# A change to a kernel

A Trainium2 kernel in Tile for eight cores. Each change is traced through the code before it is run; then its result is given, and at the end why.

## The inputs

From the reference program:

~~~python
kernel_name = 'mk_vit_tower_d1_tok_img512_r4_93eed6'
~~~

The reference program's inputs, by name, type and shape, before any split over the cores:

~~~text
x: bfloat16 [16, 3, 96, 96]
L0_tok_w: bfloat16 [128, 768]
L0_tok_b: bfloat16 [128]
L0_attn_w_q_u: bfloat16 [128, 512]
L0_attn_w_k_u: bfloat16 [128, 512]
L0_attn_w_v_u: bfloat16 [128, 512]
L0_attn_w_q_c: bfloat16 [128, 512]
L0_attn_w_k_c: bfloat16 [128, 512]
L0_attn_w_v_c: bfloat16 [128, 512]
L0_attn_w_out: bfloat16 [512, 128]
L0_ffn_Wg: bfloat16 [128, 8]
L0_ffn_W1: bfloat16 [8, 128, 512]
L0_ffn_b1: bfloat16 [8, 512]
L0_ffn_W2: bfloat16 [8, 512, 128]
L0_ffn_b2: bfloat16 [8, 128]
~~~

## The kernel

This version passes the check below.

~~~python
import concourse.bass as bass
from concourse import mybir
BF = mybir.dt.bfloat16
F32 = mybir.dt.float32
U32 = mybir.dt.uint32
ACT = mybir.ActivationFunctionType
ALU = mybir.AluOpType
AX = mybir.AxisListType
NEG = -1.0e30
EPS = 1e-5
EPS_HI = 0.0179443359375
EPS_LO = -5.5789947509765625e-05
def input_shard_spec():
    return {"x": (("core_a", "core_b", "hbm"), None, None, None)}
def kernel(tc, ins, outs):
    nc = tc.nc
    with (
        tc.sbuf_pool(name="sb", bufs=1) as sb,
        tc.psum_pool(name="ps", bufs=1) as ps,
        tc.manual_schedule(),
    ):
        _body(tc, nc, ins, outs, sb, ps)
def _body(tc, nc, ins, outs, sb, ps):
    x = ins["x"]
    out = outs[0]
    PE, DVE, AC, PL, SP = nc.tensor, nc.vector, nc.scalar, nc.gpsimd, nc.sync
    def f2(t):
        return t.rearrange("p a b -> p (a b)")
    def S(name, shape, dt=BF):
        return sb.tile(shape, dt, name=name)
    def P(name, shape, bank, dt=F32):
        return ps.tile(shape, dt, name=name, offset=bank * 2048)
    def mm(o, l, r, start, stop):
        PE.matmul(o, l, r, start=start, stop=stop, skip_group_check=True)
    w_sb = S("w_sb", [128, 784])
    x_sb = S("x_sb", [64, 12, 96])
    SP.dma_start(out=w_sb[:, 0:768], in_=ins["L0_tok_w"][:, :])
    xv = x[:, :, :, :].rearrange("b c (hp ph) w -> c b ph hp w", ph=16)
    ones1 = S("ones1", [128, 128])
    DVE.memset(ones1[:], 1.0)
    DVE.memset(x_sb[32:64].rearrange("p a b -> p (a b)").bitcast(U32), 0x3F803F80)
    def load_x(e, c, b):
        e.dma_start(out=x_sb[16 * c:16 * c + 16, 6 * b:6 * b + 6, :], in_=xv[c, b])
    load_x(AC, 0, 0)
    load_x(SP, 1, 0)
    load_x(AC, 2, 0)
    load_x(SP, 1, 1)
    load_x(AC, 2, 1)
    AC.preload_act_table_set("natural_log_exp_and_others")
    wts = {}
    for nme in ["k_u", "q_u", "v_u", "q_c", "k_c", "v_c"]:
        wts[nme] = S("w" + nme, [128, 512])
        SP.dma_start(out=wts[nme][:], in_=ins["L0_attn_w_" + nme][:, :])
    wo = S("wo", [128, 4, 128])
    SP.dma_start(out=wo[:], in_=ins["L0_attn_w_out"][:, :].rearrange("(c p) e -> p c e", p=128))
    w1 = S("w1", [128, 8, 512])
    w2 = S("w2", [128, 32, 128])
    w1v = ins["L0_ffn_W1"][:, :, :].rearrange("e d f -> d e f")
    w2v = ins["L0_ffn_W2"][:, :, :].rearrange("e (fb f) d -> f (e fb) d", f=128)
    for hlf in range(2):
        SP.dma_start(out=w1[:, 4 * hlf:4 * hlf + 4, :], in_=w1v[:, 4 * hlf:4 * hlf + 4, :])
    for hlf in range(2):
        SP.dma_start(out=w2[:, 16 * hlf:16 * hlf + 16, :], in_=w2v[:, 16 * hlf:16 * hlf + 16, :])
    ident = S("ident", [128, 128])
    cmat = S("cmat", [128, 129])
    onesm = S("onesm", [128, 128])
    zero1 = S("zero1", [128, 1])
    maskc = S("maskc", [128, 4, 36])
    masks = S("masks", [128, 4, 36])
    maska = S("maska", [128, 36])
    maskr = S("maskr", [128, 36])
    a_bd = S("a_bd", [128, 8, 128])
    p_bd = S("p_bd", [128, 8, 72])
    vT = S("vT", [128, 4, 2, 64])
    sq = S("sq", [128, 2, 64])
    b1t = S("b1t", [128, 128])
    b2t = S("b2t", [128, 128])
    two72 = S("two72", [128, 72])
    sel = S("sel", [128, 32, 144])
    epst = S("epst", [128, 1], F32)
    wg = S("wg", [128, 8])
    mhalf = S("mhalf", [72, 1], F32)
    PL.memset(mhalf[:], -0.5)
    DVE.memset(zero1[:], 0.0)
    DVE.memset(w_sb[:, 768:784], 0.0)
    DVE.memset(cmat[:, 128:129], 1.0 / 128)
    DVE.memset(epst[:], EPS)
    DVE.memset(onesm[:], 1.0 / 128)
    DVE.memset(sq[:], 0.0)
    PL.affine_select(
        out=ident[:], in_=ones1[:], pattern=[[-1, 128]], compare_op=ALU.is_equal,
        fill=0.0, base=0, channel_multiplier=1,
    )
    PL.dma_start(out=w_sb[:, 768:769], in_=ins["L0_tok_b"][:].unsqueeze(1))
    load_x(PL, 0, 1)
    DVE.tensor_scalar(cmat[:, 0:128], ident[:], 1.0 / 128, None, ALU.subtract)
    mrs = S("mrs", [128, 72])
    epsr = S("epsr", [128, 1])
    DVE.memset(mrs[:], 0.0)
    DVE.memset(epsr[:], 0.0)
    DVE.memset(epsr[0:1], EPS_HI)
    DVE.memset(epsr[32:33], EPS_LO)
    DVE.memset(a_bd[:], 0.0)
    DVE.memset(p_bd[:], 0.0)
    DVE.memset(vT[:], 0.0)
    for im in range(2):
        sl = slice(64 * im, 64 * im + 64)
        PL.affine_select(
            out=masks[sl], in_=zero1[sl].unsqueeze(1).broadcast_to([64, 4, 36]),
            pattern=[[0, 4], [-1, 36]], compare_op=ALU.is_gt, fill=NEG, base=0, channel_multiplier=1,
        )
    for im in range(2):
        sl = slice(64 * im, 64 * im + 64)
        PL.affine_select(
            out=maska[sl], in_=ones1[sl, 0:36], pattern=[[1, 36]], compare_op=ALU.is_ge,
            fill=0.0, base=0, channel_multiplier=-1,
        )
    for im in range(2):
        sl = slice(64 * im, 64 * im + 64)
        PL.affine_select(
            out=maskc[sl], in_=zero1[sl].unsqueeze(1).broadcast_to([64, 4, 36]),
            pattern=[[0, 4], [-1, 36]], compare_op=ALU.is_ge, fill=NEG, base=0, channel_multiplier=1,
        )
    PL.memset(b1t[:], 0.0)
    PL.memset(b2t[:], 0.0)
    PL.memset(two72[:], 2.0)
    PL.dma_start(out=wg[:], in_=ins["L0_ffn_Wg"][:, :])
    PL.dma_start(out=b1t[0:32, :], in_=ins["L0_ffn_b1"][:, :].rearrange("e (fb f) -> (e fb) f", f=128))
    PL.dma_start(out=b2t[0:8, :], in_=ins["L0_ffn_b2"][:, :])
    ndum = [0]
    def warm(n, bank):
        dm = P(f"dm{ndum[0]}", [128, 128], bank)
        ndum[0] += 1
        for _ in range(n):
            mm(dm[:], ones1[:], ones1[:], True, True)
    warm(20, 7)
    wT = S("wT", [64, 16, 129])
    wview = w_sb[:, :].rearrange("e (m q) -> e q m", q=16)
    qord = list(range(2, 16)) + [0, 1]
    g0 = 0
    for g, gn in enumerate([3, 3, 3, 3, 2, 2]):
        qs = qord[g0:g0 + gn]
        g0 += gn
        pw = P(f"pwT{g}", [64, 3, 129], g)
        for j, q in enumerate(qs):
            mm(pw[0:49, j, :], wview[:, q], cmat[:], True, True)
        dst = wT[0:49, qs[0]:qs[0] + len(qs), :]
        if g % 2 == 0:
            DVE.tensor_copy(dst, pw[0:49, 0:len(qs)])
        else:
            AC.copy(dst, pw[0:49, 0:len(qs)])
    xq = x_sb[:, :, :].rearrange("p bh (wp q) -> p q (bh wp)", q=16)
    hT = P("hT", [128, 72], 6)
    for i, q in enumerate(qord):
        mm(hT[:], wT[0:49, q, 0:128], xq[0:49, q], i == 0, i == 15)
    hc = S("hc", [128, 72])
    sqv = sq[:, :, 0:36]
    AC.activation(sqv, hT[:].rearrange("p (a b) -> p a b", a=2), ACT.Square)
    DVE.tensor_copy(hc[:], hT[:])
    hlo = S("hlo", [128, 72])
    DVE.tensor_tensor(hlo[:], hT[:], hc[:], ALU.subtract)
    warm(7, 7)
    pj = {}
    def proj(nme, bank):
        pt = P("p" + nme, [128, 4, 72], bank)
        for blk in range(4):
            mm(pt[:, blk, :], wts[nme][:, 128 * blk:128 * blk + 128], hc[:], True, True)
        pj[nme] = pt
    varp = P("varp", [128, 73], 4)
    mm(varp[:, 0:72], onesm[:], sqv, True, True)
    mm(varp[:, 72:73], sq[:].rearrange("p a b -> p (a b)"), onesm[:, 0:1], True, True)
    proj("k_u", 0)
    proj("q_u", 2)
    proj("v_u", 1)
    proj("q_c", 5)
    proj("k_c", 6)
    lnv = S("lnv", [128, 73], F32)
    rst = S("rst", [128, 73], F32)
    AC.activation(lnv[:], varp[:], ACT.Ln, bias=epst[:])
    AC.activation(rst[:], lnv[:], ACT.Exp, scale=-0.5)
    rcol = rst[:, 72:73]
    qk = {n: S("s" + n, [128, 4, 72]) for n in ["k_u", "q_u", "v_u", "q_c", "k_c"]}
    rb = rst[:, 0:72].unsqueeze(1).broadcast_to([128, 4, 72])
    DVE.tensor_scalar(qk["k_u"][:], pj["k_u"][:], 1.0 / 16, None, ALU.mult)
    DVE.tensor_tensor(qk["q_u"][:], pj["q_u"][:], rb, ALU.mult)
    AC.copy(qk["v_u"][:], pj["v_u"][:])
    AC.preload_act_table_set("exp_and_others")
    PL.tensor_scalar(maskr[:], maska[:], rcol, None, ALU.mult)
    wos = S("wos", [128, 4], F32)
    womn = S("womn", [128, 4])
    wt64 = S("wt64", [128, 4, 64], F32)
    wt32 = S("wt32", [128, 4, 32], F32)
    PL.tensor_tensor(wt64[:], wo[:, :, 0:64], wo[:, :, 64:128], ALU.add)
    PL.tensor_tensor(wt32[:], wt64[:, :, 0:32], wt64[:, :, 32:64], ALU.add)
    PL.tensor_copy(sel[:], ident[:, 0:32].unsqueeze(2).broadcast_to([128, 32, 144]))
    DVE.tensor_tensor(qk["q_c"][:], pj["q_c"][:], rb, ALU.mult)
    DVE.tensor_tensor(qk["k_c"][:], pj["k_c"][:], rb, ALU.mult)
    wgc = S("wgc", [128, 8])
    wgp = P("wgp", [128, 8], 3)
    mm(wgp[:], cmat[:, 0:128], wg[:], True, True)
    DVE.tensor_copy(wgc[:], wgp[:])
    def scores(p, hp, lname, rname, start):
        for hh in range(4):
            for im in range(2):
                mm(
                    p[64 * im:64 * im + 36, 36 * hh:36 * hh + 36],
                    qk[lname][64 * hp:64 * hp + 64, hh, 36 * im:36 * im + 36],
                    qk[rname][64 * hp:64 * hp + 64, hh, 36 * im:36 * im + 36],
                    start, True,
                )
    sg = P("sg", [128, 2, 512], 0)
    for hp in range(2):
        mm(sg[:, hp, 0:144], ident[:], f2(masks[:]), True, False)
    for hp in range(2):
        scores(sg[:, hp, :], hp, "k_u", "q_u", False)
    aps = []
    for hp, bank in ((0, 2), (1, 4)):
        a = P(f"ap{hp}", [128, 144], bank)
        scores(a, hp, "v_u", "q_c", True)
        aps.append(a)
    th = S("th", [128, 2, 4, 36])
    for hp in range(2):
        AC.activation(f2(th[:, hp]), sg[:, hp, 0:144], ACT.Tanh, scale=rcol)
    for hp in range(2):
        for im in range(2):
            sl = slice(64 * im, 64 * im + 36)
            DVE.tensor_tensor(
                a_bd[sl, 4 * hp:4 * hp + 4, 64 * im:64 * im + 36],
                aps[hp][sl].rearrange("p (b c) -> p b c", b=4),
                maskr[sl].unsqueeze(1).broadcast_to([36, 4, 36]),
                ALU.mult,
            )
    wog = S("wog", [128, 4, 9])
    DVE.tensor_reduce(wos[:], wt32[:], AX.X, ALU.add)
    DVE.tensor_scalar(womn[:], wos[:], -1.0 / 128, None, ALU.mult)
    DVE.tensor_scalar(wog[:, :, 8], wos[:], 1.0 / 128, None, ALU.mult)
    scp = []
    def causal(hp, bank):
        p = P(f"sc{hp}", [128, 144], bank)
        scp.append(p)
        mm(p[:], ident[:], f2(maskc[:]), True, False)
        scores(p, hp, "q_c", "k_c", False)
    causal(0, 6)
    wotp = P("wotp", [128, 4, 128], 7)
    for hh in range(4):
        mm(wotp[:, hh, :], wo[:, hh, :], ident[:], True, True)
    proj("v_c", 3)
    sus = []
    for hp, bank in ((0, 5), (1, 4)):
        su = P(f"su{hp}", [128, 4, 36], bank)
        for hh in range(4):
            mm(su[:, hh, :], a_bd[:, 4 * hp + hh, :], ones1[:, 0:36], True, False)
            mm(su[:, hh, :], a_bd[:, 4 * hp + hh, :], th[:, hp, hh, :], False, True)
        sus.append(su)
    causal(1, 2)
    t2 = S("t2", [128, 2, 144], F32)
    for hp in range(2):
        AC.activation(t2[:, hp], f2(sus[hp][:]), ACT.Tanh, scale=1.0 / 32)
    AC.copy(vT[:, :, :, 0:36], pj["v_c"][:].rearrange("p a (b c) -> p a b c", b=2))
    woT = S("woT", [128, 4, 128])
    AC.copy(woT[:], wotp[:])
    warm(4, 1)
    vw = S("vw", [128, 8, 128])
    vwps = []
    def vhead(hp, hh):
        return vT[64 * hp:64 * hp + 64, hh].rearrange("p a b -> p (a b)")
    def vout(hp):
        vwp = P(f"vwp{hp}", [128, 4, 128], hp)
        vwps.append(vwp)
        for hh in range(4):
            sl = slice(64 * hp, 64 * hp + 64)
            mm(vwp[:, hh, :], vhead(hp, hh), wo[sl, hh, :], True, False)
            mm(vwp[:, hh, :], vhead(hp, hh), womn[sl, hh:hh + 1].broadcast_to([64, 128]), False, True)
    vout(0)
    wgq = P("wgq", [128, 4, 8], 4)
    for hh in range(4):
        mm(wgq[:, hh, :], woT[:, hh, :], wgc[:], True, True)
    vout(1)
    mrp = P("mrp", [1, 72], 3)
    for i, q in enumerate(qord):
        mm(mrp[:], wT[0:49, q, 128:129], xq[0:49, q], i == 0, i == 15)
    AC.activation(vw[:, 0:4], vwps[0][:], ACT.Copy, scale=rcol)
    vwg = S("vwg", [128, 8, 9])
    u = S("u", [128, 2, 144], F32)
    z = S("z", [128, 2, 144], F32)
    m = S("m", [128, 2, 4], F32)
    d = S("d", [128, 2, 4, 36], F32)
    pe = S("pe", [128, 2, 4, 36])
    sm = S("sm", [128, 2, 4], F32)
    rs = S("rs", [128, 2, 4], F32)
    pn = S("pn", [128, 2, 4, 36])
    zv = [z[:, hp].rearrange("p (h k) -> p h k", k=36) for hp in range(2)]
    for hp in range(2):
        DVE.scalar_tensor_tensor(u[:, hp], t2[:, hp], 1.0, f2(sus[hp][:]), ALU.add, ALU.mult)
    for hp in range(2):
        DVE.scalar_tensor_tensor(z[:, hp], u[:, hp], -0.25, scp[hp][:], ALU.mult, ALU.add)
    for hp in range(2):
        DVE.tensor_reduce(m[:, hp], zv[hp], AX.X, ALU.max)
    for hp in range(2):
        DVE.tensor_tensor(d[:, hp], zv[hp], m[:, hp].unsqueeze(2).broadcast_to([128, 4, 36]), ALU.subtract)
        AC.activation(pe[:, hp], d[:, hp], ACT.Exp, scale=0.125)
    DVE.tensor_copy(wog[:, :, 0:8], wgq[:])
    vgps = []
    for hp, bank in ((0, 6), (1, 5)):
        vgp = P(f"vgp{hp}", [128, 4, 9], bank)
        vgps.append(vgp)
        for hh in range(4):
            mm(vgp[:, hh, :], vhead(hp, hh), wog[64 * hp:64 * hp + 64, hh, :], True, True)
    AC.preload_act_table_set("gelu_and_others")
    AC.activation(vw[:, 4:8], vwps[1][:], ACT.Copy, scale=rcol)
    AC.copy(mrs[0:1], mrp[:])
    for hp in range(2):
        DVE.tensor_reduce(sm[:, hp], pe[:, hp], AX.X, ALU.add)
    for hp in range(2):
        DVE.reciprocal(rs[:, hp], sm[:, hp])
    for hp in range(2):
        DVE.tensor_tensor(pn[:, hp], pe[:, hp], rs[:, hp].unsqueeze(2).broadcast_to([128, 4, 36]), ALU.mult)
    for hp in range(2):
        DVE.tensor_scalar(vwg[:, 4 * hp:4 * hp + 4], vgps[hp][:], rcol, None, ALU.mult)
    warm(9, 7)
    for hp in range(2):
        h4 = slice(4 * hp, 4 * hp + 4)
        ptps = [P(f"ptp{hp}{im}", [128, 4, 36], ((4, 3), (2, 6))[hp][im]) for im in range(2)]
        for im in range(2):
            for hh in range(4):
                mm(ptps[im][64 * im:64 * im + 36, hh, :], pn[:, hp, hh, :],
                   ident[:, 64 * im:64 * im + 36], True, True)
        DVE.tensor_copy(p_bd[0:36, h4, 0:36], ptps[0][0:36])
        AC.copy(p_bd[64:100, h4, 36:72], ptps[1][64:100])
    acc = P("acc", [72, 129], 7)
    mm(acc[:, 128:129], two72[:], epsr[:], True, True)
    mm(acc[:, 0:128], hc[:], ident[:], True, False)
    mm(acc[:, 0:128], hlo[:], ident[:], False, False)
    for h in range(8):
        mm(acc[:, 0:128], p_bd[:, h, :], vw[:, h, :], False, h == 7)
    lg = P("lg", [72, 8], 0)
    mm(lg[:], hc[:], wgc[:], True, False)
    for h in range(8):
        mm(lg[:], p_bd[:, h, :], vwg[:, h, 0:8], False, h == 7)
    groups = [(1, 1, 3), (2, 2, 3), (4, 2, 3), (6, 1, 3), (1, 1, 3), (2, 2, 3), (4, 1, 3), (5, 1, 2)]
    b0s = [sum(nb * per for _, nb, per in groups[:i]) for i in range(len(groups))]
    fps = {}
    def bias(gi):
        bank, nb, per = groups[gi]
        fps[gi] = P(f"f{gi}", [128, nb, 512], bank)
        for k in range(nb):
            s0 = b0s[gi] + k * per
            mm(fps[gi][:, k, 0:144 * per], b1t[:], f2(sel[:, s0:s0 + per, :]), True, False)
    ss = S("ss", [72, 1], F32)
    sq2 = S("sq2", [72, 129])
    rs2 = S("rs2", [72, 1], F32)
    h2s = S("h2s", [72, 128])
    mx8 = S("mx8", [72, 8], F32)
    df = S("df", [72, 1], F32)
    tr = S("tr", [72, 1], F32)
    ih = S("ih", [72, 72])
    irs = S("irs", [72, 72])
    dg = S("dg", [72, 72])
    h2n = S("h2n", [72, 128])
    xT = S("xT", [128, 2, 72])
    AC.activation(sq2[:], acc[:], ACT.Square, scale=128 ** -0.5, accum_out=ss[:])
    PL.tensor_tensor(rs2[:], ss[:], mhalf[:], ALU.pow)
    for gi in range(4):
        bias(gi)
    DVE.max(mx8[:], lg[:])
    DVE.tensor_scalar(df[:], mx8[:, 0:1], mx8[:, 1:2], 0.5, ALU.subtract, ALU.mult)
    DVE.tensor_copy(h2s[:], acc[:, 0:128])
    DVE.tensor_scalar(h2n[:], h2s[:], -1.0, None, ALU.mult)
    AC.activation(tr[:], df[:], ACT.Tanh, scale=rs2[:])
    DVE.tensor_scalar(ih[:], ident[0:72, 0:72], rs2[:], 0.5, ALU.mult, ALU.mult)
    PL.tensor_scalar(irs[:], ident[0:72, 0:72], rs2[:], None, ALU.mult)
    DVE.scalar_tensor_tensor(dg[:], ih[:], tr[:], ih[:], ALU.mult, ALU.add)
    xTp = P("xTp", [128, 2, 72], 0)
    mm(xTp[:, 1], h2s[:], irs[:], True, False)
    mm(xTp[:, 1], h2n[:], dg[:], False, True)
    mm(xTp[:, 0], h2s[:], dg[:], True, True)
    DVE.tensor_copy(xT[:], xTp[:])
    def ffn1(gi):
        bank, nb, per = groups[gi]
        for j in range(nb * per):
            blk = b0s[gi] + j
            mm(fps[gi][:, j // per, 144 * (j % per):144 * (j % per) + 144],
               w1[:, blk // 4, 128 * (blk % 4):128 * (blk % 4) + 128], f2(xT[:]), False, True)
    gs = {}
    gs = {}
    def gelu(gi):
        bank, nb, per = groups[gi]
        n = nb * per
        g = S(f"g{gi}", [128, n, 144])
        AC.activation(g[:].rearrange("p (a b) c -> p a (b c)", a=nb), fps[gi][:, :, 0:144 * per], ACT.Gelu)
        if gi == 7:
            gs[gi] = g
            return
        gs[gi] = S(f"gs{gi}", [128, n, 72])
        DVE.tensor_tensor(gs[gi][:], g[:, :, 0:72], g[:, :, 72:144], ALU.add)
    accT = P("accT", [128, 72], 0)
    def ffn2(gi):
        bank, nb, per = groups[gi]
        n = nb * per
        for j in range(n):
            blk = b0s[gi] + j
            if gi < 6:
                mm(accT[:], w2[:, blk, :], gs[gi][:, j, :], blk == 0, blk == b0s[6] - 1)
            elif gi < 7:
                mm(acc[:, 0:128], gs[gi][:, j, :], w2[:, blk, :], False, False)
            else:
                for i in range(2):
                    mm(acc[:, 0:128], gs[gi][:, j, 72 * i:72 * i + 72], w2[:, blk, :], False, blk == 31 and i == 1)
    def up(gi):
        if gi > 3:
            bias(gi)
        ffn1(gi)
    for gi in range(4):
        up(gi)
        gelu(gi)
    for h in range(8):
        mm(acc[:, 0:128], p_bd[:, h, :], vwg[:, h, 8:9].broadcast_to([128, 128]), False, False)
    mm(acc[:, 0:128], mrs[:], ones1[:], False, False)
    mm(acc[:, 0:128], two72[:], b2t[:], False, False)
    ffn2(0)
    up(4)
    gelu(4)
    up(5)
    gelu(5)
    ffn2(1)
    up(6)
    ffn2(2)
    up(7)
    ffn2(3)
    ffn2(4)
    ffn2(5)
    accS = S("accS", [128, 72])
    DVE.tensor_copy(accS[:], accT[:])
    gelu(6)
    gelu(7)
    mm(acc[:, 0:128], accS[:], ident[:], False, False)
    ffn2(6)
    ffn2(7)
    ob = S("ob", [72, 128])
    DVE.tensor_copy(ob[:], acc[:, 0:128])
    every = S("every", [36, 8, 256])
    with tc.collective(replica_groups=[list(range(8))], shared_outs=[every[:]], sems=1) as cc:
        (recv,) = cc.sems
        inc = cc.remote_dma_broadcast_einops(
            every[:], ob[:], remote_sem=recv, repeat="R (q two) f -> S q R (two f)", sizes={"two": 2}
        )
        cc.wait_inc(recv, inc, acquire=[every[:]])
    SP.dma_start(out=out[:, :, :].flatten().rearrange("(r q f) -> q r f", r=8, q=36), in_=every[:])
~~~

## The check

Each version is built for the chip and then run in the instruction-level simulator with its race detector on. The run must end, and the outputs must be finite and agree with the reference within bounds. A version can fail by a data race, a semaphore race, a deadlock, NaN or inf, wrong values, a read of memory that it has not written, or a refusal by the build. The simulator fills memory that was never written with NaN and refuses most reads of bytes that still belong to an earlier tile. Tile gives a tile its slot at its first write; tiles of one tag take their slots in the order in which the code first writes them, while other ready work may be reordered; a deadlock over slots is found when the kernel is built. The race detector takes semaphore waits and drains, with what follows from them, as order. Queue order serves between TensorE's matmuls and transposes, except in the row-tile case below; on another engine it does not order a compute instruction's write after an earlier compute instruction's read, whatever the distance. It also counts as data races, when nothing orders them, two engines on one PSUM bank and 32-partition quadrant, reads included; two matmuls from different row tiles of one tiling mode into one bank and quadrant; and two Pool instructions in which different Q7 cores both read or both write the same 16 partitions, the cores being counted from each operand's start partition. A wait on an engine's compute instruction covers its earlier compute instructions. Most reads of SBUF or PSUM bytes last written under another tensor's name are refused, padding included.

## Change 1, to the kernel above

~~~diff
--- before.py
+++ after.py
@@ -195,10 +195,11 @@
     PL.tensor_copy(sel[:], ident[:, 0:32].unsqueeze(2).broadcast_to([128, 32, 144]))
     DVE.tensor_tensor(qk["q_c"][:], pj["q_c"][:], rb, ALU.mult)
     DVE.tensor_tensor(qk["k_c"][:], pj["k_c"][:], rb, ALU.mult)
-    wgc = S("wgc", [128, 8])
+    wgc = S("wgc", [128, 9])
+    DVE.memset(wgc[:, 8:9], 0.0)
     wgp = P("wgp", [128, 8], 3)
     mm(wgp[:], cmat[:, 0:128], wg[:], True, True)
-    DVE.tensor_copy(wgc[:], wgp[:])
+    DVE.tensor_copy(wgc[:, 0:8], wgp[:])
     def scores(p, hp, lname, rname, start):
         for hh in range(4):
             for im in range(2):
@@ -235,16 +236,18 @@
     DVE.tensor_scalar(womn[:], wos[:], -1.0 / 128, None, ALU.mult)
     DVE.tensor_scalar(wog[:, :, 8], wos[:], 1.0 / 128, None, ALU.mult)
     scp = []
+    b1c = S("b1c", [128, 32])
     def causal(hp, bank):
         p = P(f"sc{hp}", [128, 144], bank)
         scp.append(p)
         mm(p[:], ident[:], f2(maskc[:]), True, False)
         scores(p, hp, "q_c", "k_c", False)
     causal(0, 6)
+    proj("v_c", 3)
+    AC.copy(vT[:, :, :, 0:36], pj["v_c"][:].rearrange("p a (b c) -> p a b c", b=2))
     wotp = P("wotp", [128, 4, 128], 7)
     for hh in range(4):
         mm(wotp[:, hh, :], wo[:, hh, :], ident[:], True, True)
-    proj("v_c", 3)
     sus = []
     for hp, bank in ((0, 5), (1, 4)):
         su = P(f"su{hp}", [128, 4, 36], bank)
@@ -256,10 +259,8 @@
     t2 = S("t2", [128, 2, 144], F32)
     for hp in range(2):
         AC.activation(t2[:, hp], f2(sus[hp][:]), ACT.Tanh, scale=1.0 / 32)
-    AC.copy(vT[:, :, :, 0:36], pj["v_c"][:].rearrange("p a (b c) -> p a b c", b=2))
     woT = S("woT", [128, 4, 128])
     AC.copy(woT[:], wotp[:])
-    warm(4, 1)
     vw = S("vw", [128, 8, 128])
     vwps = []
     def vhead(hp, hh):
@@ -272,14 +273,24 @@
             mm(vwp[:, hh, :], vhead(hp, hh), wo[sl, hh, :], True, False)
             mm(vwp[:, hh, :], vhead(hp, hh), womn[sl, hh:hh + 1].broadcast_to([64, 128]), False, True)
     vout(0)
-    wgq = P("wgq", [128, 4, 8], 4)
-    for hh in range(4):
-        mm(wgq[:, hh, :], woT[:, hh, :], wgc[:], True, True)
-    vout(1)
     mrp = P("mrp", [1, 72], 3)
     for i, q in enumerate(qord):
         mm(mrp[:], wT[0:49, q, 128:129], xq[0:49, q], i == 0, i == 15)
+    wgq = P("wgq", [128, 4, 8], 4)
+    for hh in range(4):
+        mm(wgq[:, hh, :], woT[:, hh, :], wgc[:, 0:8], True, True)
+    vout(1)
+    b1p = P("b1p", [128, 32], 7)
+    mm(b1p[:], b1t[:], ident[:, 0:32], True, True)
     AC.activation(vw[:, 0:4], vwps[0][:], ACT.Copy, scale=rcol)
+    AC.copy(mrs[0:1], mrp[:])
+    AC.copy(wog[:, :, 0:8], wgq[:])
+    vgps = []
+    for hp, bank in ((0, 6), (1, 5)):
+        vgp = P(f"vgp{hp}", [128, 4, 9], bank)
+        vgps.append(vgp)
+        for hh in range(4):
+            mm(vgp[:, hh, :], vhead(hp, hh), wog[64 * hp:64 * hp + 64, hh, :], True, True)
     vwg = S("vwg", [128, 8, 9])
     u = S("u", [128, 2, 144], F32)
     z = S("z", [128, 2, 144], F32)
@@ -299,53 +310,62 @@
     for hp in range(2):
         DVE.tensor_tensor(d[:, hp], zv[hp], m[:, hp].unsqueeze(2).broadcast_to([128, 4, 36]), ALU.subtract)
         AC.activation(pe[:, hp], d[:, hp], ACT.Exp, scale=0.125)
-    DVE.tensor_copy(wog[:, :, 0:8], wgq[:])
-    vgps = []
-    for hp, bank in ((0, 6), (1, 5)):
-        vgp = P(f"vgp{hp}", [128, 4, 9], bank)
-        vgps.append(vgp)
-        for hh in range(4):
-            mm(vgp[:, hh, :], vhead(hp, hh), wog[64 * hp:64 * hp + 64, hh, :], True, True)
     AC.preload_act_table_set("gelu_and_others")
+    AC.copy(b1c[:], b1p[:])
     AC.activation(vw[:, 4:8], vwps[1][:], ACT.Copy, scale=rcol)
-    AC.copy(mrs[0:1], mrp[:])
     for hp in range(2):
         DVE.tensor_reduce(sm[:, hp], pe[:, hp], AX.X, ALU.add)
     for hp in range(2):
         DVE.reciprocal(rs[:, hp], sm[:, hp])
     for hp in range(2):
         DVE.tensor_tensor(pn[:, hp], pe[:, hp], rs[:, hp].unsqueeze(2).broadcast_to([128, 4, 36]), ALU.mult)
-    for hp in range(2):
-        DVE.tensor_scalar(vwg[:, 4 * hp:4 * hp + 4], vgps[hp][:], rcol, None, ALU.mult)
-    warm(9, 7)
+    warm(5, 7)
+    acc = P("acc", [72, 129], 7)
+    mm(acc[:, 128:129], two72[:], epsr[:], True, True)
+    mm(acc[:, 0:128], hc[:], ident[:], True, False)
+    mm(acc[:, 0:128], hlo[:], ident[:], False, False)
     for hp in range(2):
         h4 = slice(4 * hp, 4 * hp + 4)
-        ptps = [P(f"ptp{hp}{im}", [128, 4, 36], ((4, 3), (2, 6))[hp][im]) for im in range(2)]
+        ptps = [P(f"ptp{hp}{im}", [128, 4, 36], ((4, 3), (2, 1))[hp][im]) for im in range(2)]
         for im in range(2):
             for hh in range(4):
                 mm(ptps[im][64 * im:64 * im + 36, hh, :], pn[:, hp, hh, :],
                    ident[:, 64 * im:64 * im + 36], True, True)
         DVE.tensor_copy(p_bd[0:36, h4, 0:36], ptps[0][0:36])
-        AC.copy(p_bd[64:100, h4, 36:72], ptps[1][64:100])
-    acc = P("acc", [72, 129], 7)
-    mm(acc[:, 128:129], two72[:], epsr[:], True, True)
-    mm(acc[:, 0:128], hc[:], ident[:], True, False)
-    mm(acc[:, 0:128], hlo[:], ident[:], False, False)
+        if hp == 0:
+            DVE.tensor_copy(p_bd[64:100, h4, 36:72], ptps[1][64:100])
+        else:
+            AC.copy(p_bd[64:100, h4, 36:72], ptps[1][64:100])
+    DVE.tensor_scalar(vwg[:, 0:4], vgps[0][:], rcol, None, ALU.mult)
+    AC.activation(vwg[:, 4:8], vgps[1][:], ACT.Copy, scale=rcol)
     for h in range(8):
         mm(acc[:, 0:128], p_bd[:, h, :], vw[:, h, :], False, h == 7)
-    lg = P("lg", [72, 8], 0)
+    lg = P("lg", [72, 9], 0)
     mm(lg[:], hc[:], wgc[:], True, False)
+    mm(lg[:, 8:9], mrs[:], ones1[:, 0:1], False, False)
     for h in range(8):
-        mm(lg[:], p_bd[:, h, :], vwg[:, h, 0:8], False, h == 7)
+        mm(lg[:], p_bd[:, h, :], vwg[:, h, :], False, h == 7)
     groups = [(1, 1, 3), (2, 2, 3), (4, 2, 3), (6, 1, 3), (1, 1, 3), (2, 2, 3), (4, 1, 3), (5, 1, 2)]
     b0s = [sum(nb * per for _, nb, per in groups[:i]) for i in range(len(groups))]
     fps = {}
+    def region(gi):
+        bank, nb, per = groups[gi]
+        fps[gi] = P(f"f{gi}", [128, nb, 512], bank)
     def bias(gi):
         bank, nb, per = groups[gi]
-        fps[gi] = P(f"f{gi}", [128, nb, 512], bank)
+        region(gi)
         for k in range(nb):
             s0 = b0s[gi] + k * per
             mm(fps[gi][:, k, 0:144 * per], b1t[:], f2(sel[:, s0:s0 + per, :]), True, False)
+    def lay_bias(gi):
+        bank, nb, per = groups[gi]
+        region(gi)
+        for k in range(nb):
+            s0 = b0s[gi] + k * per
+            DVE.tensor_copy(
+                fps[gi][:, k, 0:144 * per].rearrange("p (a b) -> p a b", a=per),
+                b1c[:, s0:s0 + per].unsqueeze(2).broadcast_to([128, per, 144]),
+            )
     ss = S("ss", [72, 1], F32)
     sq2 = S("sq2", [72, 129])
     rs2 = S("rs2", [72, 1], F32)
@@ -360,21 +380,26 @@
     xT = S("xT", [128, 2, 72])
     AC.activation(sq2[:], acc[:], ACT.Square, scale=128 ** -0.5, accum_out=ss[:])
     PL.tensor_tensor(rs2[:], ss[:], mhalf[:], ALU.pow)
-    for gi in range(4):
+    for gi in range(3):
         bias(gi)
-    DVE.max(mx8[:], lg[:])
+    DVE.max(mx8[:], lg[:, 0:8])
+    DVE.tensor_copy(h2s[:], acc[:, 0:128])
     DVE.tensor_scalar(df[:], mx8[:, 0:1], mx8[:, 1:2], 0.5, ALU.subtract, ALU.mult)
-    DVE.tensor_copy(h2s[:], acc[:, 0:128])
     DVE.tensor_scalar(h2n[:], h2s[:], -1.0, None, ALU.mult)
+    mcol = S("mcol", [72, 1], F32)
+    DVE.tensor_copy(mcol[:], lg[:, 8:9])
     AC.activation(tr[:], df[:], ACT.Tanh, scale=rs2[:])
     DVE.tensor_scalar(ih[:], ident[0:72, 0:72], rs2[:], 0.5, ALU.mult, ALU.mult)
-    PL.tensor_scalar(irs[:], ident[0:72, 0:72], rs2[:], None, ALU.mult)
+    DVE.tensor_scalar(irs[:], ident[0:72, 0:72], rs2[:], None, ALU.mult)
     DVE.scalar_tensor_tensor(dg[:], ih[:], tr[:], ih[:], ALU.mult, ALU.add)
-    xTp = P("xTp", [128, 2, 72], 0)
-    mm(xTp[:, 1], h2s[:], irs[:], True, False)
-    mm(xTp[:, 1], h2n[:], dg[:], False, True)
-    mm(xTp[:, 0], h2s[:], dg[:], True, True)
-    DVE.tensor_copy(xT[:], xTp[:])
+    xTps = [P(f"xTp{i}", [128, 72], (6, 0)[i]) for i in range(2)]
+    mm(xTps[1][:], h2s[:], irs[:], True, False)
+    mm(xTps[0][:], h2s[:], dg[:], True, True)
+    mm(xTps[1][:], h2n[:], dg[:], False, True)
+    AC.copy(xT[:, 0], xTps[0][:])
+    DVE.tensor_copy(xT[:, 1], xTps[1][:])
+    mdg = S("mdg", [72, 72])
+    DVE.tensor_scalar(mdg[:], ident[0:72, 0:72], mcol[:], None, ALU.mult)
     def ffn1(gi):
         bank, nb, per = groups[gi]
         for j in range(nb * per):
@@ -382,57 +407,63 @@
             mm(fps[gi][:, j // per, 144 * (j % per):144 * (j % per) + 144],
                w1[:, blk // 4, 128 * (blk % 4):128 * (blk % 4) + 128], f2(xT[:]), False, True)
     gs = {}
-    gs = {}
+    gv = {}
     def gelu(gi):
         bank, nb, per = groups[gi]
         n = nb * per
         g = S(f"g{gi}", [128, n, 144])
         AC.activation(g[:].rearrange("p (a b) c -> p a (b c)", a=nb), fps[gi][:, :, 0:144 * per], ACT.Gelu)
-        if gi == 7:
-            gs[gi] = g
-            return
-        gs[gi] = S(f"gs{gi}", [128, n, 72])
-        DVE.tensor_tensor(gs[gi][:], g[:, :, 0:72], g[:, :, 72:144], ALU.add)
+        gv[gi] = g
     accT = P("accT", [128, 72], 0)
     def ffn2(gi):
         bank, nb, per = groups[gi]
         n = nb * per
         for j in range(n):
             blk = b0s[gi] + j
-            if gi < 6:
-                mm(accT[:], w2[:, blk, :], gs[gi][:, j, :], blk == 0, blk == b0s[6] - 1)
+            if gi < 5:
+                mm(accT[:], w2[:, blk, :], gs[gi][:, j, :], blk == 0, blk == b0s[5] - 1)
             elif gi < 7:
                 mm(acc[:, 0:128], gs[gi][:, j, :], w2[:, blk, :], False, False)
             else:
                 for i in range(2):
-                    mm(acc[:, 0:128], gs[gi][:, j, 72 * i:72 * i + 72], w2[:, blk, :], False, blk == 31 and i == 1)
-    def up(gi):
-        if gi > 3:
-            bias(gi)
+                    mm(acc[:, 0:128], gv[gi][:, j, 72 * i:72 * i + 72], w2[:, blk, :], False, blk == 31 and i == 1)
+    def gsum(gi):
+        gs[gi] = S(f"gs{gi}", [128, gv[gi].shape[1], 72])
+        DVE.tensor_tensor(gs[gi][:], gv[gi][:, :, 0:72], gv[gi][:, :, 72:144], ALU.add)
+    for gi in range(4):
+        if gi == 3:
+            bias(3)
         ffn1(gi)
-    for gi in range(4):
-        up(gi)
         gelu(gi)
-    for h in range(8):
-        mm(acc[:, 0:128], p_bd[:, h, :], vwg[:, h, 8:9].broadcast_to([128, 128]), False, False)
-    mm(acc[:, 0:128], mrs[:], ones1[:], False, False)
+    mm(acc[:, 0:128], mdg[:], ones1[0:72, :], False, False)
     mm(acc[:, 0:128], two72[:], b2t[:], False, False)
+    lay_bias(4)
+    gsum(0)
     ffn2(0)
-    up(4)
+    ffn1(4)
     gelu(4)
-    up(5)
+    bias(5)
+    ffn1(5)
     gelu(5)
+    gsum(1)
+    gsum(2)
+    lay_bias(6)
     ffn2(1)
-    up(6)
+    ffn1(6)
+    gelu(6)
     ffn2(2)
-    up(7)
+    bias(7)
+    ffn1(7)
+    gelu(7)
+    gsum(3)
     ffn2(3)
+    gsum(4)
     ffn2(4)
-    ffn2(5)
+    gsum(5)
     accS = S("accS", [128, 72])
     DVE.tensor_copy(accS[:], accT[:])
-    gelu(6)
-    gelu(7)
+    gsum(6)
+    ffn2(5)
     mm(acc[:, 0:128], accS[:], ident[:], False, False)
     ffn2(6)
     ffn2(7)
~~~

### Trace

1. The diff, hunk by hunk.
 - `wgc` grows to 9 columns: column 8 is memset, the copy goes to 0:8.
 - `b1c` [128,32] is added. `proj("v_c", 3)` and the `vT` copy move ahead of `wotp`.
 - The old `vT` copy and `warm(4, 1)` go.
 - `mrp` moves ahead of `wgq`; `b1p` arrives in bank 7; the `wog[:, :, 0:8]` copy moves to ScalarE; `vgps` (banks 6, 5) move ahead of the softmax.
 - `acc` opens before `ptps`; `ptp11` moves from bank 6 to bank 1; `p_bd` and `vwg` writes are redistributed between DVE and AC; `lg` gets 9 columns; `lay_bias` is added.
 - `bias` runs for three groups first; `mcol`, `mdg` and two `xTps` tiles (banks 6, 0) appear; `irs` moves to DVE.
 - Gelu sums become `gsum`; groups 4 and 6 use `lay_bias`; `accT` stops after group 4.

2. `wgc` and `lg`. `DVE.memset(wgc[:, 8:9], 0.0)` and the copy to `0:8` cover all nine columns before `mm(lg[:], hc[:], wgc[:], True, False)`. `wgq` reads only `wgc[:, 0:8]`, matching its [128,4,8] shape. Column 8 of `lg` then receives 0, `mrs`·`ones1[:, 0:1]`, and eight terms with `vwg[:, h, 8]`. That is the mean which the old code added to `acc` directly. `mrs` is zeroed by DVE and row 0 is filled by `AC.copy(mrs[0:1], mrp[:])`, earlier in the code. The start matmul clears bank 0 and sets columns 0:9; later ones accumulate. The value is complete.

3. Does putting `vgps` before the softmax overwrite live tiles? Bank 6 holds `sc0`, read by `z[:, 0]`; bank 5 holds `su0`, read by `u[:, 0]`; both reads now stand later in the code. A release depends on every accessor, so the first write of `vgp0` must wait for z0 and that of `vgp1` for u0. The remaining question is a cycle. PE order: `vout(0)`, `mrp`, `wgq` (bank 4, waits for u1's read of `su1`), `vout(1)`, `b1p`, `vgps`. DVE reaches u0, u1, z0 needing only `t2`, the two `su` and the two `sc` tiles. `t2` is on AC ahead of `woT`, `vw`, `mrs` and the `wog` copy. `sc1` comes from `causal(1, 2)`, earlier on PE. Nothing in u or z needs `wgq`, `wog` or `vgp`. The chain AC t2 → DVE u, z → PE wgq, vgp → AC wog is acyclic, the `wog` copy standing between `wgq` and `vgp`.

4. AC order after that: the `wog` copy waits for `wgq`, then the `pe` exponentials wait for `d` on DVE, which needs only z and m. `b1c` waits for `b1p`, whose bank 7 predecessor `wotp` is released by the `woT` copy, earlier on AC. Moving the `vT` copy before `t2` makes AC wait for `proj("v_c")`, which PE issues before `su`. No instruction there waits backwards.

5. Banks of the middle part. `ptp00` bank 4 follows `wgq` (read by AC `wog`); `ptp01` bank 3 follows `mrp` (AC `mrs`); `ptp10` bank 2 follows `sc1` (DVE z1); `ptp11` bank 1 follows `vwp1` (AC `vw[:, 4:8]`). `acc` in bank 7 follows `warm(5, 7)`, then `b1p`'s reader `b1c`. `vgp0` stays in bank 6 until DVE reads it, and `ptp11` no longer competes for it. Column 128 of `acc` is written first; the next start clears only bits, and the column is never accumulated again, so its data stay.

6. `xTps`: index 0 is bank 6, index 1 bank 0. Bank 6 held `vgp0`, read for `vwg[:, 0:4]`. Would `f3` collide? `for gi in range(3)` leaves `bias(3)` for the later loop, after `AC.copy(xT[:, 0], xTps[0][:])`. Bank 0's `lg` has its last reader in the `mcol` copy, before `xTps[1]`. Each transpose sum has its own bank, so the interleaved starts do not clear each other.

7. `lay_bias` is the bold part: DVE seeds PSUM and `ffn1` uses start False. The Trainium skill page on PSUM states that VectorE writes leave the written-bits alone, and that a matmul without the first flag adds where the bit is set and overwrites where it is clear. Are the bits set? Group 4: bank 1, columns 0:432. `f0` there ran `bias(0)` with start True over 0:432 on 128 partitions, then `ffn1(0)`; all of those bits are set. No start touches bank 1 between `f0` and `f4`. Group 6: bank 4, columns 0:432; `f2` (banks 4 and 5, per=3) set the same columns in bank 4; `bias(7)` starts only in bank 5. So blocks 18..20 and 27..29 add onto the seeds.

8. Seed values: `b1p[f, j]` = sum over p of `b1t[p, f]`·`ident[p, j]` = `b1t[j, f]`, exact in bf16. The copy writes fp32 PSUM, a legal 4-byte write, with shape [128,3,144] on both sides. DVE's write waits for the gelu that reads `f0` or `f2`, and `ffn1` waits for DVE through the tile `f4` or `f6`.

9. The feed-forward indices: `b0s` = 0, 3, 9, 15, 18, 21, 27, 30. `accT` starts at block 0 and stops at 20 (`b0s[5] - 1`), after groups 0..4 in order. Groups 5 and 6 use `gs`; group 7 uses `gv`, blocks 30 and 31. Each `gsum` precedes its `ffn2`: 0; 1 and 2; 3; 4; 5; 6. `accS` is copied after `ffn2(4)`. `bias(5)` takes banks 2 and 3 after gelu(1); `bias(7)` takes bank 5 after gelu(2). DVE's `gsum(1)`, `gsum(2)`, `lay_bias(6)` wait only for earlier gelus. All 32 blocks are counted once.

10. `mdg` = diag(`mcol`) in bf16, with `ones1[0:72, :]`, K = 72: the mean on every column of `acc[:, 0:128]`. One more rounding of a small term; the former operands were bf16 also. It is added after `sq2` and `h2s` read `acc`, as the old mean terms were.

11. Engine rules: no GpSimd operand is in PSUM, `irs` left GpSimd, AC copies with a scale of `rcol` have an fp32 [128,1] operand, and `vwg`'s halves are disjoint. Row tiles: `vgp1` runs on rows 64..127 in bank 5 and `vgp0` on rows 0..63 in bank 6, separate banks. SBUF growth is a few hundred bytes.

12. Weighing: the riskiest new access is `ffn1(4)` and `ffn1(6)` accumulating on DVE-written PSUM; it is closed by the bits left by `bias(0)` and `bias(2)` over the same 432 columns. The early `vgps` close by the acyclic chain of step 3. The forecast is a pass, with residual doubt on the slot handover.

Verdict before the run: it passes the check (chance of passing: 85 in 100).

### Result

The version passed the check.

## Why change 1 passed

A near version deadlocked:

~~~text
concourse.bass_interp.DeadlockException: Deadlock detected!
Tile xTp1_604 (needed by I-605, InstMatmult from kernel.py::34) is waiting for a slot of tag 'offset=0 bytes=2048 bufs=1 align_bytes=32' of pool 'ps' (bufs=1); all of that tag's slots are held by lg_560.
If the tiles on a line above must be live at the same time, raise bufs= for their tag or give some of them another tag.
If tiles on the same bytes must be live at the same time, give one of them other bytes, for example with offset= or a larger ring window.
Core 0, ins I-606, InstMatmult from kernel.py::34 deadlocked waiting for instruction I-605, InstMatmult from kernel.py::34 to start in instruction I-606
[cut]
~~~

From that version to this one:

~~~diff
--- before.py
+++ after.py
@@ -381,5 +381,5 @@
     AC.activation(sq2[:], acc[:], ACT.Square, scale=128 ** -0.5, accum_out=ss[:])
     PL.tensor_tensor(rs2[:], ss[:], mhalf[:], ALU.pow)
-    for gi in range(4):
+    for gi in range(3):
         bias(gi)
     DVE.max(mx8[:], lg[:, 0:8])
@@ -387,9 +387,11 @@
     DVE.tensor_scalar(df[:], mx8[:, 0:1], mx8[:, 1:2], 0.5, ALU.subtract, ALU.mult)
     DVE.tensor_scalar(h2n[:], h2s[:], -1.0, None, ALU.mult)
+    mcol = S("mcol", [72, 1], F32)
+    DVE.tensor_copy(mcol[:], lg[:, 8:9])
     AC.activation(tr[:], df[:], ACT.Tanh, scale=rs2[:])
     DVE.tensor_scalar(ih[:], ident[0:72, 0:72], rs2[:], 0.5, ALU.mult, ALU.mult)
     DVE.tensor_scalar(irs[:], ident[0:72, 0:72], rs2[:], None, ALU.mult)
     DVE.scalar_tensor_tensor(dg[:], ih[:], tr[:], ih[:], ALU.mult, ALU.add)
-    xTps = [P(f"xTp{i}", [128, 72], (5, 0)[i]) for i in range(2)]
+    xTps = [P(f"xTp{i}", [128, 72], (6, 0)[i]) for i in range(2)]
     mm(xTps[1][:], h2s[:], irs[:], True, False)
     mm(xTps[0][:], h2s[:], dg[:], True, True)
@@ -397,7 +399,5 @@
     AC.copy(xT[:, 0], xTps[0][:])
     DVE.tensor_copy(xT[:, 1], xTps[1][:])
-    mcol = S("mcol", [72, 1], F32)
     mdg = S("mdg", [72, 72])
-    DVE.tensor_copy(mcol[:], lg[:, 8:9])
     DVE.tensor_scalar(mdg[:], ident[0:72, 0:72], mcol[:], None, ALU.mult)
     def ffn1(gi):
@@ -432,4 +432,6 @@
         DVE.tensor_tensor(gs[gi][:], gv[gi][:, :, 0:72], gv[gi][:, :, 72:144], ALU.add)
     for gi in range(4):
+        if gi == 3:
+            bias(3)
         ffn1(gi)
         gelu(gi)
~~~

The tightest place is bank 0. `lg` holds it until its last reader has run, and `xTps[1]` needs it. In the passing version `DVE.tensor_copy(mcol[:], lg[:, 8:9])` stands before both `mm(xTps[1][:], h2s[:], irs[:], True, False)` and `DVE.tensor_copy(xT[:, 1], xTps[1][:])`, so the handover finishes first.

The near version issued the `mcol` copy after the `xT` copies. DVE could not get past the `xT[:, 1]` copy without `xTp1`, and `xTp1` could not get its slot until `mcol` had read `lg`. The order on DVE is read from the diff; the message states the slot half: `xTp1_604` waits for the slot of `offset=0`, "held by lg_560", and I-606 waits for I-605. The deciding rule, from the message and the stated slot behaviour, is that a slot passes on only after every access of the earlier tile.

The near version also put `xTps[0]` in bank 5, which `f2` (banks 4 and 5) already held. Only `gelu(2)` frees `f2`, and it needs `xT`. That would likely have been a second cycle (not run alone). Bank 6 avoids it, because `bias(3)`, which claims bank 6 for `f3`, now comes only at `if gi == 3:`, behind the copy that frees `xTps[0]`.

The seeds of `lay_bias` hold by a skill-page rule: VectorE writes leave the written-bits alone, and `bias(0)` and `bias(2)` set them over the same 432 columns.

On a chip. No chip run of this version is shown, and a pass in the simulator leaves that open.

The trace in hindsight. The forecast was right. Step 6 decided it: "Bank 0's `lg` has its last reader in the `mcol` copy, before `xTps[1]`", together with the deferred `bias(3)`, is what the near version lacked. Step 3 likewise closed the early `vgps` by following the chain through DVE and AC. Recounted: `b0s` is 0, 3, 9, 15, 18, 21, 27, 30; `accT` stops at block 20; groups 4 and 6 hold blocks 18 to 20 and 27 to 29. No step rested on left-out lines. The pass settles the doubt about slot handover in step 12 and, for the simulator only, the accumulation onto DVE-written PSUM.

To carry over. When a tile takes the bank of an earlier tile, check that every reader of the earlier one is issued, on its own engine, before any instruction there that waits for the new tile. Check as well that a bank claimed early is not freed only by work that needs the new tile.
